# A change to a kernel

A Trainium2 kernel in raw Bass. Each change is traced through the code before it is run; then its result is given, and at the end why.

## The inputs

The reference program's inputs, by name, type and shape:

~~~text
x: float32 [128, 32, 256]
ctx_768: float32 [128, 257, 192]
L0_xattn_Wq: float32 [256, 512]
L0_xattn_Wk: float32 [192, 512]
L0_xattn_Wv: float32 [192, 512]
L0_xattn_Wo: float32 [512, 256]
L0_xattn_bo: float32 [256]
L0_attn_ln_g: float32 [256]
L0_attn_ln_b: float32 [256]
L0_attn_Wx: float32 [256, 256]
L0_attn_Ww: float32 [256, 256]
L0_attn_bw: float32 [256]
L0_attn_Wk: float32 [256, 256]
L0_attn_Wv: float32 [256, 256]
L0_attn_Wr: float32 [256, 256]
L0_attn_Wo: float32 [256, 256]
L0_ffn_U1: float32 [256, 64]
L0_ffn_V1: float32 [64, 1024]
L0_ffn_b1: float32 [1024]
L0_ffn_U2: float32 [1024, 64]
L0_ffn_V2: float32 [64, 256]
L0_ffn_b2: float32 [256]
~~~

## The kernel

This version passes the check below. Parts that the changes do not touch are left out, as marked.

~~~python
from contextlib import ExitStack
import concourse.bass as bass
import concourse.mybir as mybir
import numpy as np
F32 = mybir.dt.float32
F32R = mybir.dt.float32r
U8 = mybir.dt.uint8
ACT = mybir.ActivationFunctionType
ALU = mybir.AluOpType
AX = mybir.AxisListType
B, S, D = 128, 32, 256
L, C = 257, 192
H, DH = 8, 64
INNER = H * DH
F, R = 1024, 64
G = 8
NG = B // G
T = G * S
P = 128
LP = L + 1
LT = 2
SCALE = DH ** -0.5
EPS = 1e-5
A_MIN = 2.0 ** -25
BLK = 8
NB = S // BLK
RING = 3
BANKS = 4
PREP, HERE, POST, FFN, END = 1, 0, -1, -2, -3
FILL1 = [["Sq", "Qf", "WV"], ["O2"], [], ["Qa0"], [], ["Qa1", "H0"], ["Qb"], ["Sp", "H2"]]
FILL2 = [[], ["Y3", "Y1", "XT"], ["q0", "q2", "Y2", "XT2"], ["z", "q1", "XT3"], ["q3", "k", "Pf"], ["r"], ["v"],
         ["TP"]]
NEXT, OLD, OLDER = NG - 1, NG - 2, NG - 3
ENDING = {(NG, 0): [("Sq", OLD), ("WV", NEXT), ("Qf", OLDER)], (NG, 1): [("O2", OLD), ("Y3", OLDER), ("Y1", NEXT)],
          (NG, 2): [("Y2", OLD), ("XT2", NEXT)], (NG, 3): [("z", NEXT)], (NG, 4): [("k", NEXT), ("XT3", OLD)],
          (NG, 5): [("r", NEXT), ("Pf", OLD)], (NG, 6): [("v", NEXT), ("H0", OLD)],
          (NG, 7): [("H2", OLD), ("Qf", OLD), ("Sp", NEXT)],
          (NG + 1, 0): [("Sq", NEXT), ("Y3", OLD), ("O2", NEXT)], (NG + 1, 2): [("Y2", NEXT)],
          (NG + 1, 3): [("XT3", NEXT)], (NG + 1, 4): [("Pf", NEXT)], (NG + 1, 5): [("H0", NEXT)],
          (NG + 1, 7): [("H2", NEXT), ("Qf", NEXT), ("Y3", NEXT)]}
BEGINNING = {1: ["XT"], 2: ["q0", "q2", "q1", "q3"], 3: ["Qa0"], 5: ["Qa1"], 6: ["Qb"]}
BUSY = {("Y2", OLD): 4, ("XT2", NEXT): 5, ("H2", OLD): 2, ("Y3", OLD): 1, ("O2", NEXT): 3, ("Y2", NEXT): 9,
        ("XT3", NEXT): 1, ("Pf", NEXT): 1, ("H2", NEXT): 3, ("Qf", NEXT): 1}
TILES = {"WV": ["WV0", "WV1"]}
# ... lines 45 to 48 left out
SHIFT = {"XT": PREP, "TP": HERE}
# ... lines 50 to 54 left out
FIRST, LAST = -1, NG + 1
# ... lines 56 to 69 left out
def bank_table():
    table = {}
    for i in range(FIRST, LAST + 1):
        for b in range(G):
            for part in fills(i, b):
                for name, g in part:
                    for n in TILES.get(name, [name]):
                        k = len(table)
                        table[n, g] = (k % BANKS, k // BANKS + 1)
    return table
BANK = bank_table()
HATS = 9
DECAYS = 5
class Chain:
    def __init__(self, engine, sem):
        self.engine, self.sem, self.k = engine, sem, 0
    def sign(self, instruction):
        instruction.then_inc(self.sem, 1)
        self.k += 1
        return self.k
    def need(self, k):
        self.engine.wait_ge(self.sem, k)
    def link(self, instruction):
        self.need(self.sign(instruction))
def build(nc, a, out):
    with ExitStack() as ctx:
        def sb(name, shape, dt=F32):
            return ctx.enter_context(nc.sbuf_tensor(name, shape, dt))
        def ps(name, shape):
            return ctx.enter_context(nc.psum_tensor(name, shape, F32))
        def sem(name):
            return ctx.enter_context(nc.semaphore(name))
        wq_h, wq_l = (sb(n, [P, 2, INNER], F32R) for n in ("wq_h", "wq_l"))
        wk = sb("wk", [P, 4, C])
        wv_w = sb("wv", [P, 2, H, DH])
        wo_h, wo_l = (sb(n, [P, 4, D], F32R) for n in ("wo_h", "wo_l"))
        w2_h, w2_l = (sb(n, [P, 3, 2, D], F32R) for n in ("w2_h", "w2_l"))
        wz_h, wz_l = (sb(n, [P, 2, D], F32R) for n in ("wz_h", "wz_l"))
        wo2_h, wo2_l = (sb(n, [P, 2, D], F32R) for n in ("wo2_h", "wo2_l"))
        u1, u2 = sb("u1", [P, 2, 2 * R]), sb("u2", [P, 8, R])
        v1, v2 = sb("v1", [P, F]), sb("v2", [P, D])
        bo, b2 = sb("bo", [P, D]), sb("b2", [P, D])
        vecs = sb("vecs", [P, 14])
        ident = sb("ident", [P, P])
        mask = sb("mask", [P, P], U8)
        head = sb("head", [P, 2, 2, H])
        same = sb("same", [P, G])
        diag = sb("diag", [P, S])
        raw_t = [sb(f"raw_t{i}", [P, 2, LP]) for i in range(RING)]
        raw_n = [sb(f"raw_n{i}", [P, LT, C]) for i in range(RING)]
# ... lines 120 to 125 left out
        psp = sb("psp", [P, G, S])
# ... lines 127 to 136 left out
        xn1, xt2 = sb("xn1", [P, 2, D]), sb("xt2", [P, 2, T])
        xt2_h, xt2_l = (sb(n, [P, 2, T], F32R) for n in ("xt2_h", "xt2_l"))
        at, kt, rt_, vt = (sb(n, [P, 2, T]) for n in ("at", "kt", "rt", "vt"))
        su, inv = sb("su", [P, 2 * T]), sb("inv", [P, 2 * T])
        tot, itot, pr = sb("tot", [P, T // 2]), sb("itot", [P, T // 4]), sb("pr", [P, T // 4, 4])
        wb, cf = sb("wb", [P, T // 16, NB]), sb("cf", [P, T // 16, 9])
        ke, rhat = sb("ke", [P, 2 * T]), sb("rhat", [P, 2 * T])
        khat = sb("khat", [P, NB * (2 * T + BLK)])
        s2 = sb("s2", [P, 8, P])
        o2_h, o2_l = (sb(n, [P, 2, T], F32R) for n in ("o2_h", "o2_l"))
        xn2, xt3 = sb("xn2", [P, 2, D]), sb("xt3", [P, 2, T])
        pf, qf = sb("pf", [P, T]), sb("qf", [P, T])
        hid = sb("hid", [P, 8, T])
        ob = sb("ob", [P, 2, D])
        wxt_raw, ww_raw, tail_t = hid[:, 0:2], hid[:, 2:4], hid[:, 4].rearrange("p (c b) -> p c b", c=2)
        vt_all = hid[:, 5:7].rearrange("p c t -> p (c t)")
        raw_w = qk[1][:].rearrange("p b s -> p (b s)")
        w2_raw, wo_raw, wo2_raw = raw_w[:, 0:1536], raw_w[:, 1536:2560], raw_w[:, 2560:3072]
        wq_raw = khat[:, 0:1024]
        mask_raw, bw_raw = hid[:, 7, 0:P], hid[:, 7, P:P + 2]
        scores = ps("scores", [P, 2, 512])
        ptp = ps("ptp", [P, LT, 256])
        acc = ps("acc", [P, 2, 256])
        gb = [ps(f"gb{i}", [P, 2, 256]) for i in range(BANKS)]
        wq_in, wk_in, id_in, small_in, wb_in, x_in, xb_in, vsp_in, vt_out, out_done = (
            sem(n) for n in ("wq_in", "wk_in", "id_in", "small_in", "wb_in", "x_in", "xb_in", "vsp_in", "vt_out",
                             "out_done"))
        ctxt_in = [sem(f"ctxt_in{i}") for i in range(RING)]
        ctxn_in = [sem(f"ctxn_in{i}") for i in range(RING)]
        bank_filled = [sem(f"bank_filled{i}") for i in range(BANKS)]
        bank_drained = [sem(f"bank_drained{i}") for i in range(BANKS)]
        names = ("half_ready zeros_ready small_ready scores_ready nmax_ready exp_ready probs_ready pt_ready ptev_ready "
                 "acc_ready pc_ready ptm_ready var0_ready var1_ready var2_ready rstd0_ready rstd1_ready rstd2_ready xn0_ready xn1_ready xn2_ready xb_ready ob_ready "
                 "wq_ready weights_ready wz_h_ready xt1_h_ready xt2_h_ready xt2_l_ready o_h_ready o2_h_ready tanh_ready dec_ready hat_ready dve_chain").split()
        s = {n: sem(n) for n in names}
        x_v = a["x"].rearrange("(g t p) d -> g p t d", g=NG, p=P)
        out_v = out.rearrange("(g t p) d -> g p t d", g=NG, p=P)
        ctxt_v, ctxn_v = a["ctx_t"], a["ctx_n"]
        scratch = nc.dram_tensor("tail_values", [B, INNER], F32, kind="Internal").ap()
        SMALL = [(mask_raw, a["mask"]), (bw_raw, a["bw"]), (head[:], a["head"]), (same[:], a["same"]),
                 (diag[:], a["diag"]), (vecs[:, 0:2], a["ln_g"]), (vecs[:, 2:4], a["ln_b"]),
                 (vecs[:, 6:14], a["b1"])]
        WEIGHTS = [(wv_w[:], a["wv"]), (tail_t, a["ctx_tail"]), (bo[:], a["bo"]), (wo_raw, a["wo"].rearrange("p c d -> p (c d)")),
                   (wxt_raw, a["wxt"]), (ww_raw, a["ww"]), (w2_raw[:, 0:512], a["wk2"].rearrange("p c d -> p (c d)")), (w2_raw[:, 512:1024], a["wv2"].rearrange("p c d -> p (c d)")),
                   (w2_raw[:, 1024:1536], a["wr2"].rearrange("p c d -> p (c d)")), (wo2_raw, a["wo2"].rearrange("p c d -> p (c d)")), (u1[:], a["u1"]), (v1[:], a["v1"]),
                   (u2[:], a["u2"]), (v2[:], a["v2"]), (b2[:], a["b2"])]
        W_S, W_B = 16 * len(SMALL), 16 * len(WEIGHTS)
        block = ctx.enter_context(nc.Block())
        @block.sync
        def _(sp):
            def load_t(n):
                if n >= RING:
                    sp.wait_ge(s["scores_ready"], 2 * (n - RING + 1))
                sp.dma_start(raw_t[n % RING][:], ctxt_v[n]).then_inc(ctxt_in[n % RING], 16)
            def load_n(n):
                if n >= RING:
                    sp.wait_ge(s["acc_ready"], 3 * (n - RING + 1))
                sp.dma_start(raw_n[n % RING][:], ctxn_v[n]).then_inc(ctxn_in[n % RING], 16)
            def load_x(g):
                if g > 0:
                    sp.wait_ge(s["xn0_ready"], g)
                sp.dma_start(xin[:], x_v[g]).then_inc(x_in, 16)
            def load_xb(g):
                if g > 0:
                    bank, k = BANK["Y1", g - 1]
                    sp.wait_ge(bank_drained[bank], k)
                sp.dma_start(xb[:], x_v[g]).then_inc(xb_in, 16)
            def load_tail_values(g):
                if g == 0:
                    sp.wait_ge(s["zeros_ready"], 1)
                    sp.wait_ge(vt_out, 16)
                else:
                    bank, k = BANK["WV1", g - 1]
                    sp.wait_ge(bank_filled[bank], k)
                for h in range(H):
                    cols = slice(h * DH, (h + 1) * DH)
                    for half in range(2):
                        sp.dma_start(vsp[half * 64 + h:half * 64 + 64:H, cols], scratch[g * G:(g + 1) * G, cols])\
                            .then_inc(vsp_in, 16)
            def store(g):
                bank, k = BANK["Y3", g]
                sp.wait_ge(bank_drained[bank], k)
                sp.dma_start(out_v[g], ob[:]).then_inc(out_done, 16)
            load_x(0)
            sp.dma_start(ident[:], a["ident"]).then_inc(id_in, 16)
            sp.dma_start(wk[:], a["wk"]).then_inc(wk_in, 16)
            load_t(0)
# ... lines 224 to 230 left out
            for i in range(0, LAST + 2):
                for b in range(G):
# ... lines 233 to 241 left out
                    if n + RING < B:
                        load_t(n + RING)
                        load_n(n + RING)
            sp.wait_ge(out_done, 16 * NG)
        @block.tensor
        def _(pe):
            mm = nc.tensor.matmul
            def tile(name, g):
                bank, k = BANK[name, g]
                if k > 1:
                    pe.wait_ge(bank_drained[bank], k - 1)
                return gb[bank]
            def done(name, g, last):
                last.then_inc(bank_filled[BANK[name, g][0]], 1)
            def drained(name, g):
                bank, k = BANK[name, g]
                pe.wait_ge(bank_drained[bank], k)
            def terms(out_, factors):
                products = [(w, x) for (w_h, w_l), (x_h, x_l) in factors
                            for w, x in ((w_h, x_h), (w_l, x_h), (w_h, x_l))]
                for k, (w, x) in enumerate(products):
                    last = mm(out_, w, x, start=k == 0, stop=k == len(products) - 1)
                return last
            def turn(name, g):
                x_, ready = {"XT": (xn0, "xn0_ready"), "XT2": (xn1, "xn1_ready"), "XT3": (xn2, "xn2_ready")}[name]
                out_ = tile(name, g)
                pe.wait_ge(s[ready], g + 1)
                for t in range(2):
                    for c in range(2):
                        last = nc.tensor.transpose(out_[:, c, t * P:(t + 1) * P], x_[:, t, c * P:(c + 1) * P],
                                                   ident[:])
                done(name, g, last)
            def q(p, g):
                out_ = tile(f"q{p}", g)
                drained("XT", g)
                if g == 0 and p == 0:
                    pe.wait_ge(s["wq_ready"], 1)
                p_ = slice(p * P, (p + 1) * P)
                last = terms(out_[:, 0], [((wq_h[:, c, p_], wq_l[:, c, p_]), (xt1_h[:, c], xt1_l[:, c]))
                                          for c in range(2)])
                done(f"q{p}", g, last)
            def qk_wide(j, g):
                even, odd = tile(f"Qa{j}e", g), tile(f"Qa{j}o", g)
                drained(f"q{j}", g)
                drained(f"q{j + 2}", g)
                if g == 0 and j == 0:
                    pe.wait_ge(wk_in, 16)
                for k in range(2):
                    p = j + 2 * k
                    last_even = mm(even[:, k], wk[0:64, p, 0:P], qs[0:64, p], start=True, stop=True)
                    last_odd = mm(odd[:, k], wk[64:128, p, 0:P], qs[64:128, p], start=True, stop=True)
                done(f"Qa{j}e", g, last_even)
                done(f"Qa{j}o", g, last_odd)
            def qk_rest(g):
                even, odd = tile("Qbe", g), tile("Qbo", g)
                for j in range(2):
                    for k in range(2):
                        p, half = j + 2 * k, slice(64 * k, 64 * k + 64)
                        last_even = mm(even[half, j], wk[0:64, p, P:C], qs[0:64, p], start=True, stop=True)
                        last_odd = mm(odd[half, j], wk[64:128, p, P:C], qs[64:128, p], start=True, stop=True)
                done("Qbe", g, last_even)
                done("Qbo", g, last_odd)
# ... lines 304 to 317 left out
            def turn_probs(n):
                pe.wait_ge(s["probs_ready"], n + 1)
                if n > 0:
                    pe.wait_ge(s["ptev_ready"], n)
                for r in range(2):
                    for t in range(LT):
                        last = nc.tensor.transpose(ptp[:, t, r * P:(r + 1) * P],
                                                   probs[n % 2][:, r, t * P:(t + 1) * P], ident[:])
                last.then_inc(s["pt_ready"], 1)
# ... lines 327 to 340 left out
            def tail_values():
                out_ = tile("VT", 0)
                pe.wait_ge(wb_in, W_B)
                flat = out_[:].rearrange("p c t -> p (c t)")
                mm(flat, tail_t[:, 0], wv_w[:, 0].rearrange("p h d -> p (h d)"), start=True, stop=False)
                last = mm(flat, tail_t[0:64, 1], wv_w[0:64, 1].rearrange("p h d -> p (h d)"), start=False, stop=True)
                done("VT", 0, last)
            def wz_product():
                out_ = tile("WZ", 0)
                pe.wait_ge(wb_in, W_B)
                for i in range(2):
                    for j in range(2):
                        last = mm(out_[:, i], wxt_raw[:, j, i * P:(i + 1) * P], ww_raw[:, j], start=j == 0,
                                  stop=j == 1)
                done("WZ", 0, last)
            def turn_tails(g):
                out_ = tile("TP", g)
                pe.wait_ge(s["ptm_ready"], (g + 1) * G)
                for r in range(2):
                    last = mm(out_[:, 0, 0:S], ptm[g % 2][:, r].rearrange("p a b h -> p (a b h)"), diag[:],
                              start=r == 0, stop=r == 1)
                done("TP", g, last)
            def wv(g):
                out_ = [tile("WV0", g), tile("WV1", g)]
                pe.wait_ge(s["pc_ready"], (g + 1) * G)
                def head(h, w, x_, start=False, stop=False):
                    return mm(out_[h // 4][64 * (h % 2):64 * (h % 2) + 64, h % 4 // 2], w, x_, start=start, stop=stop)
# ... lines 368 to 370 left out
                drained("TP", g)
                pe.wait_ge(vsp_in, 256 * (g + 1))
                for i in range(2):
                    for h in pairs[i]:
# ... lines 375 to 382 left out
            def y1(g):
                out_ = tile("Y1", g)
                drained("WV1", g)
                if g == 0:
                    pe.wait_ge(s["weights_ready"], 1)
                for t in range(2):
                    t_ = slice(t * P, (t + 1) * P)
                    last = terms(out_[:, t], [((o_h[:, p, t_], o_l[:, p, t_]), (wo_h[:, p], wo_l[:, p]))
                                              for p in range(4)])
                done("Y1", g, last)
            def project(name, g):
                w_h, w_l = {"z": (wz_h, wz_l), "k": (w2_h[:, 0], w2_l[:, 0]), "r": (w2_h[:, 2], w2_l[:, 2])}[name]
                out_ = tile(name, g)
                if name == "z":
                    pe.wait_ge(s["xt2_l_ready"], g + 1)
                    if g == 0:
                        drained("WZ", 0)
                for o in range(2):
                    o_ = slice(o * P, (o + 1) * P)
                    last = terms(out_[:, o], [((w_h[:, c, o_], w_l[:, c, o_]), (xt2_h[:, c], xt2_l[:, c]))
                                              for c in range(2)])
                done(name, g, last)
            def v(g):
                out_ = tile("v", g)
                for t in range(2):
                    t_ = slice(t * P, (t + 1) * P)
                    last = terms(out_[:, t], [((xt2_h[:, c, t_], xt2_l[:, c, t_]), (w2_h[:, 1, c], w2_l[:, 1, c]))
                                              for c in range(2)])
                done("v", g, last)
            def s_tiles(c, g):
                even, odd = tile(f"S{2 * c}", g), tile(f"S{2 * c + 1}", g)
                pe.wait_ge(s["hat_ready"], HATS * (g + 1))
                for t in range(2):
                    t_ = slice(t * P, (t + 1) * P)
# ... lines 417 to 426 left out
            def o2_(g):
                out_ = tile("O2", g)
                drained("S3", g)
                drained("v", g)
                for j in range(8):
                    t, h = j // 4, j % 4
                    r0 = 64 * (h % 2)
                    last = mm(out_[r0:r0 + 64, h // 2, t * P:(t + 1) * P], vt[:, t, h * 64:(h + 1) * 64], s2[:, j],
                              start=True, stop=True)
                done("O2", g, last)
            def y2(g):
                out_ = tile("Y2", g)
                drained("O2", g)
                for t in range(2):
                    t_ = slice(t * P, (t + 1) * P)
                    last = terms(out_[:, t], [((o2_h[:, c, t_], o2_l[:, c, t_]), (wo2_h[:, c], wo2_l[:, c]))
                                              for c in range(2)])
                done("Y2", g, last)
            def pf_(g):
                out_ = tile("Pf", g)
                drained("XT3", g)
                for c in range(2):
                    last = mm(out_[:, 0], u1[:, c], xt3[:, c], start=c == 0, stop=c == 1)
                done("Pf", g, last)
            def hidden(i, g):
                even, odd = tile(f"H{i}", g), tile(f"H{i + 1}", g)
                drained("Pf", g)
                for c in range(2):
                    f = (2 * i + 2 * c) * P
                    last_even = mm(even[:, c], v1[0:64, f:f + P], pf[0:64], start=True, stop=True)
                    last_odd = mm(odd[:, c], v1[64:128, f + P:f + 2 * P], pf[64:128], start=True, stop=True)
                done(f"H{i}", g, last_even)
                done(f"H{i + 1}", g, last_odd)
            def qf_(g):
                out_ = tile("Qf", g)
                drained("H3", g)
                for c in range(8):
                    r0 = 64 * (c % 2)
                    last = mm(out_[r0:r0 + 64, 0], u2[:, c], hid[:, c], start=c < 2, stop=c > 5)
                done("Qf", g, last)
            def y3(g):
                out_ = tile("Y3", g)
                drained("Qf", g)
                for t in range(2):
                    last = mm(out_[:, t], qf[:, t * P:(t + 1) * P], v2[:], start=True, stop=True)
                done("Y3", g, last)
            steps = {"WV": wv, "Y1": y1, "v": v, "O2": o2_, "Y2": y2, "Pf": pf_, "Qf": qf_, "Y3": y3,
                     "TP": turn_tails, "VT": lambda g: tail_values(), "WZ": lambda g: wz_product()}
            for n in ("XT", "XT2", "XT3"):
                steps[n] = lambda g, n=n: turn(n, g)
            for n in "zkr":
                steps[n] = lambda g, n=n: project(n, g)
            for i in range(4):
                steps[f"q{i}"] = lambda g, i=i: q(i, g)
            steps["Sp"], steps["Sq"] = lambda g: s_tiles(0, g), lambda g: s_tiles(1, g)
            for j in range(2):
                steps[f"Qa{j}"] = lambda g, j=j: qk_wide(j, g)
            steps["Qb"] = qk_rest
            for i in (0, 2):
                steps[f"H{i}"] = lambda g, i=i: hidden(i, g)
            def stay_busy(count):
                pe.wait_ge(s["exp_ready"], 2 * B)
                for k in range(count):
                    mm(scores[:, 0, 0:256], ident[:], v1[:, 0:256], start=True, stop=True)
            pe.wait_ge(id_in, 16)
            for i in range(FIRST, LAST + 1):
                for b in range(G):
                    n = i * G + b
                    before, behind = fills(i, b)
                    if 0 <= n < B:
                        turn_probs(n)
                    if 0 <= n + 1 < B:
                        score(n + 1)
# ... lines 500 to 508 left out
        def _(act):
            go = nc.scalar.activation
            def wait_tile(name, g):
                bank, k = BANK[name, g]
                act.wait_ge(bank_filled[bank], k)
                return gb[bank]
            def drain(name, g, last):
                last.then_inc(bank_drained[BANK[name, g][0]], 1)
            def exps(n):
                act.wait_ge(s["nmax_ready"], n + 1)
                if n > 1:
                    act.wait_ge(s["ptm_ready"], n - 1)
                for r in range(2):
                    go(probs[n % 2][:, r, 0:L], scores[:, r, 0:L], ACT.Exp, bias=nmax[:, r:r + 1],
                       accum_out=rsum[:, r:r + 1]).then_inc(s["exp_ready"], 1)
            def pt_out(n):
                act.wait_ge(s["pt_ready"], n + 1)
                go(pt[:], ptp[:], ACT.Copy).then_inc(s["ptev_ready"], 1)
            def pc_out(n):
                act.wait_ge(s["acc_ready"], 3 * n + 3)
                b = n % G
                go(pc[:, :, b * S:(b + 1) * S],
                   acc[:].rearrange("p c (h s) -> p (c h) s", h=H)[:, 0:H + H // 2], ACT.Copy)\
                    .then_inc(s["pc_ready"], 1)
            def step(name, g):
                if name in ("Y1", "Y2", "Y3", "TP") or name[0] == "S":
                    return
                for n in TILES.get(name, [name]):
                    t = wait_tile(n, g)
                    if n == "XT":
                        go(xt1_h[:], t[:], ACT.Copy).then_inc(s["xt1_h_ready"], 1)
                    elif n == "XT2":
                        for c in range(2):
                            last = go(xt2[:, c], t[:, c], ACT.Identity, scale=vecs[:, c:c + 1],
                                      bias=vecs[:, 2 + c:3 + c])
                        drain(n, g, last)
                        bank, k = BANK["XT2", g]
                        act.wait_ge(bank_drained[bank], k)
                        go(xt2_h[:], xt2[:], ACT.Copy).then_inc(s["xt2_h_ready"], 1)
                    elif n == "XT3":
                        drain(n, g, go(xt3[:], t[:], ACT.Copy))
                    elif n[0] == "q":
                        drain(n, g, go(qs[:, int(n[1])], t[:, 0], ACT.Copy, scale=SCALE))
                    elif n[:2] in ("Qa", "Qb"):
                        of_batch = "p k (b s) -> p k b s"
                        if n[1] == "a":
                            h = 2 * int(n[2]) + (n[3] == "o")
                            to = qk[g % 2][:, :, 0:256].rearrange("p b (k h s) -> p k h b s", k=2, s=S)[:, :, h]
                        else:
                            to = qk[g % 2][:, :, 256:384].rearrange("p b (j o s) -> p o j b s", o=2, s=S)                                [:, int(n[2] == "o")]
                        drain(n, g, go(to, t[:].rearrange(of_batch, b=G), ACT.Copy))
                    elif n[:2] == "WV":
                        go(o_h[:, 2 * int(n[2]):2 * int(n[2]) + 2], t[:], ACT.Copy).then_inc(s["o_h_ready"], 1)
                    elif n == "VT":
                        drain(n, g, go(vt_all, t[:].rearrange("p c t -> p (c t)"), ACT.Copy))
                    elif n == "WZ":
                        go(wz_h[:], t[:], ACT.Copy).then_inc(s["wz_h_ready"], 1)
                    elif n == "z":
                        for c in range(2):
                            last = go(at[:, c], t[:, c], ACT.Tanh, scale=0.5, bias=vecs[:, 4 + c:5 + c])
                        last.then_inc(s["tanh_ready"], 1)
                        act.wait_ge(s["tanh_ready"], 2 * g + 1)
                        drain(n, g, go(at[:], at[:], ACT.Copy, scale=-0.5, bias=0.5))
                    elif n == "r":
                        go(rt_[:], t[:], ACT.Tanh, scale=0.5).then_inc(s["tanh_ready"], 1)
                        act.wait_ge(s["tanh_ready"], 2 * g + 2)
                        drain(n, g, go(rt_[:], rt_[:], ACT.Copy, scale=0.5, bias=0.5))
                    elif n == "k":
                        drain(n, g, go(kt[:], t[:], ACT.Copy))
                    elif n == "v":
                        drain(n, g, go(vt[:], t[:], ACT.Copy))
                    elif n == "O2":
                        go(o2_h[:], t[:], ACT.Copy).then_inc(s["o2_h_ready"], 1)
                    elif n == "Pf":
                        drain(n, g, go(pf[:], t[:, 0], ACT.Copy))
                    elif n[0] == "H":
                        i = int(n[1])
                        for c in range(2):
                            f = 4 * (i // 2) + 2 * c + i % 2
                            last = go(hid[:, f], t[:, c], ACT.Gelu_apprx_tanh, bias=vecs[:, 6 + f:7 + f])
                        drain(n, g, last)
                    elif n == "Qf":
                        drain(n, g, go(qf[:], t[:, 0], ACT.Copy))
            act.dma_start(wq_raw, a["wq"].rearrange("p c d -> p (c d)")).then_inc(wq_in, 16)
            for dst, src in SMALL:
                act.dma_start(dst, src).then_inc(small_in, 16)
            act.wait_ge(s["half_ready"], 1)
            go(warm[:], half[:], ACT.Exp)
            act.wait_ge(s["xn0_ready"], 1)
            act.dma_start(xin[:], x_v[1]).then_inc(x_in, 16)
            for i in range(FIRST, LAST + 1):
                for b in range(G):
# ... lines 601 to 604 left out
                    if i == 0 and b == 3:
                        act.wait_ge(s["weights_ready"], 1)
                    if 0 <= n < B:
                        pt_out(n)
# ... lines 609 to 612 left out
                    if i == 0 and b == 3:
                        bank, k = BANK["VT", 0]
                        act.wait_ge(bank_drained[bank], k)
                        act.dma_start(scratch, vt_all).then_inc(vt_out, 16)
                    if 0 <= n < B:
# ... lines 618 to 621 left out
        def _(dve):
# ... lines 623 to 626 left out
            def wait_tile(name, g):
                bank, k = BANK[name, g]
                dve.wait_ge(bank_filled[bank], k)
                return gb[bank]
            def drain(name, g, last):
                last.then_inc(bank_drained[BANK[name, g][0]], 1)
            def drained(name, g):
                bank, k = BANK[name, g]
                dve.wait_ge(bank_drained[bank], k)
            def norm_stats(x, ln):
                for t in range(2):
                    last = v_.bn_stats(stats[:, ln, t], x[:, t])
                link(last)
                for t in range(2):
                    last = v_.bn_aggr(mv[:, ln, t], stats[:, ln, t])
                link(last)
                v_.tensor_scalar(ve[:, ln], mv[:, ln, :, 1], EPS * EPS / (1.0 + EPS) if ln == 1 else EPS, None,
                                 ALU.add).then_inc(s[f"var{ln}_ready"], 1)
            def norm_apply(x, ln, g, xn_):
                dve.wait_ge(s[f"rstd{ln}_ready"], g + 1)
                for t in range(2):
                    last = v_.tensor_scalar(xn_[:, t], x[:, t], mv[:, ln, t, 0:1], rstd[:, ln, t:t + 1],
                                            ALU.subtract, ALU.mult)
                last.then_inc(s[f"xn{ln}_ready"], 1)
            def nmaxs(n):
                dve.wait_ge(s["scores_ready"], 2 * n + 2)
                v_.tensor_reduce(nmax[:], scores[:, :, 0:L], AX.X, ALU.max, negate=True)\
                    .then_inc(s["nmax_ready"], 1)
            def norm_probs(n):
                dve.wait_ge(s["exp_ready"], 2 * n + 2)
                link(v_.reciprocal(rinv[:], rsum[:]))
                p_ = probs[n % 2]
                v_.tensor_tensor(p_[:, :, 0:L], p_[:, :, 0:L],
                                 rinv[:].rearrange("p (r o) -> p r o", o=1).to_broadcast([P, 2, L]),
                                 ALU.mult).then_inc(s["probs_ready"], 1)
# ... lines 662 to 666 left out
            def decay(g, k, instruction):
                instruction.then_inc(s["dec_ready"], 1)
            def decayed(g, k):
                dve.wait_ge(s["dec_ready"], DECAYS * g + k)
            def step(n, g):
                if n == "ln0":
                    dve.wait_ge(x_in, 16 * (g + 1))
                    norm_stats(xin, 0)
                elif n == "xn0":
                    if g > 0:
                        bank, k = BANK["XT", g - 1]
                        dve.wait_ge(bank_filled[bank], k)
                    norm_apply(xin, 0, g, xn0)
                elif n == "xn1":
                    norm_apply(x12[g % 2], 1, g, xn1)
                elif n == "xn2":
                    norm_apply(x12[g % 2], 2, g, xn2)
                elif n == "XT":
                    t = wait_tile(n, g)
                    dve.wait_ge(s["xt1_h_ready"], g + 1)
                    drain(n, g, v_.tensor_tensor(xt1_l[:], t[:], xt1_h[:].bitcast(F32), ALU.subtract))
                elif n == "XT2":
                    dve.wait_ge(s["xt2_h_ready"], g + 1)
                    v_.tensor_tensor(xt2_l[:], xt2[:], xt2_h[:].bitcast(F32), ALU.subtract)\
                        .then_inc(s["xt2_l_ready"], 1)
                elif n[:2] == "WV":
                    j = int(n[2])
                    t = wait_tile(n, g)
                    dve.wait_ge(s["o_h_ready"], 2 * g + j + 1)
                    j_ = slice(2 * j, 2 * j + 2)
                    drain(n, g, v_.tensor_tensor(o_l[:, j_], t[:], o_h[:, j_].bitcast(F32), ALU.subtract))
                elif n == "O2":
                    t = wait_tile(n, g)
                    dve.wait_ge(s["o2_h_ready"], g + 1)
                    drain(n, g, v_.tensor_tensor(o2_l[:], t[:], o2_h[:].bitcast(F32), ALU.subtract))
                elif n == "WZ":
                    t = wait_tile(n, g)
                    dve.wait_ge(s["wz_h_ready"], 1)
                    drain(n, g, v_.tensor_tensor(wz_l[:], t[:], wz_h[:].bitcast(F32), ALU.subtract))
                elif n == "psp":
# ... lines 707 to 710 left out
                elif n == "Y1":
                    dve.wait_ge(s["xb_ready"], g + 1)
                    t = wait_tile(n, g)
                    drain(n, g, v_.tensor_tensor(x12[g % 2][:], t[:], xb[:], ALU.add))
# ... lines 715 to 721 left out
                elif n == "Y3":
                    dve.wait_ge(s["ob_ready"], g + 1)
                    t = wait_tile(n, g)
                    drain(n, g, v_.tensor_tensor(ob[:], t[:], ob[:], ALU.add))
# ... lines 726 to 748 left out
                    need(marks["i2"])
                    decay(g, 4, v_.tensor_tensor(pr[:], inv[:].rearrange("p (m h j) -> p m h j", h=2, j=4)[:, :, 1],
                                                 halves[:, :, 1:2].to_broadcast([P, T // 4, 4]), ALU.mult))
                elif n == "cf":
                    v_.tensor_copy(cf[:, :, 0:9:4], firsts[:, :, 1:NB])
                    link(v_.tensor_tensor(wb[:].rearrange("p n (q o) -> p (n q) o", o=1), halves[:, :, 0:1],
                                          halves[:, :, 1:2], ALU.mult))
                    link(v_.tensor_tensor(cf[:, :, 3:8:4], wb[:, :, 1:3], firsts[:, :, 2:4], ALU.mult))
                    decay(g, 5, v_.tensor_tensor(cf[:, :, 6:7], wb[:, :, 1:2], cf[:, :, 7:8], ALU.mult))
            GAPS = [[["psp-1"], [], ["S2-2", "S3-2", "WV0-1", "WV1-1"]],
                    [[], [], ["O2-2", "Y3-3", "Y1-1"]],
                    [["XT+1", "xn1-1"], [], []],
                    [["Y2-2"], ["XT2-1", "xn2-2"], []],
                    [[], ["su-1"], ["i0-1", "i1-1", "i2-1", "ti-1"]],
                    [["ln0+2"], ["pr-1", "cf-1"], []],
                    [["xn0+2"], [], []],
                    [[], [], ["S0-1", "S1-1"]]]
            def gap(i, b, k):
                for item in GAPS[b][k]:
                    n, g = item[:-2], i + int(item[-2:])
                    if 0 <= g < NG:
                        step(n, g)
            v_.memset(half[:], -0.5).then_inc(s["half_ready"], 1)
            step("ln0", 0)
            step("xn0", 0)
            def split(raw, hi, lo, then=None):
                link(v_.tensor_copy(hi, raw))
                last = v_.tensor_tensor(lo, raw, hi.bitcast(F32), ALU.subtract)
                if then is not None:
                    last.then_inc(then, 1)
            def constants():
                dve.wait_ge(s["wq_ready"], 1)
                v_.memset(vsp[:], 0.0).then_inc(s["zeros_ready"], 1)
                v_.memset(s2[:], 0.0)
                v_.memset(su[:], 1.0)
                v_.memset(inv[:], 1.0)
                v_.memset(khat[:], 0.0)
                dve.wait_ge(small_in, W_S)
                v_.tensor_copy(mask[:], mask_raw)
                v_.tensor_scalar(vecs[:, 4:6], bw_raw, 0.5, None, ALU.mult)
                v_.tensor_scalar(vecs[:, 0:2], vecs[:, 0:2], (1.0 + EPS) ** -0.5, None, ALU.mult)\
                    .then_inc(s["small_ready"], 1)
                dve.wait_ge(s["small_ready"], 1)
            whole, of_three = "p c d -> p (c d)", "p w c d -> p (w c d)"
            w2_parts = [x[:].rearrange(of_three) for x in (w2_h, w2_l)]
            dve.wait_ge(wq_in, 16)
            split(wq_raw, wq_h[:].rearrange(whole), wq_l[:].rearrange(whole), s["wq_ready"])
            for i in range(FIRST, LAST + 2):
                for b in range(G):
# ... lines 798 to 806 left out
                        constants()
                    if (i, b) == (0, 0):
                        dve.wait_ge(wb_in, W_B)
                        split(w2_raw[:, 0:1024], *(x[:, 0:1024] for x in w2_parts))
                    if (i, b) == (0, 1):
                        split(wo_raw, wo_h[:].rearrange(whole), wo_l[:].rearrange(whole))
                    if (i, b) == (0, 2):
                        split(w2_raw[:, 1024:1536], *(x[:, 1024:1536] for x in w2_parts))
                        split(wo2_raw, wo2_h[:].rearrange(whole), wo2_l[:].rearrange(whole), s["weights_ready"])
                    if (i, b) == (0, 5):
                        step("WZ", 0)
        @block.gpsimd
        def _(pool):
            p_ = nc.gpsimd
            def drained(name, g):
                bank, k = BANK[name, g]
                pool.wait_ge(bank_drained[bank], k)
            def tail_column(n):
                g, b = n // G, n % G
                pool.wait_ge(s["probs_ready"], n + 1)
                if b == 0 and g > 1:
                    bank, k = BANK["TP", g - 2]
                    pool.wait_ge(bank_filled[bank], k)
                p_.tensor_tensor(ptm[g % 2][:, :, :, b],
                                 probs[n % 2][:, :, L - 1:L].rearrange("p r (o u) -> p r o u", o=1)
                                 .to_broadcast([P, 2, 2, H]), head[:], ALU.mult).then_inc(s["ptm_ready"], 1)
            def hat(n, g):
# ... lines 834 to 840 left out
                if n == "k0":
                    drained("k", g)
                    pool.wait_ge(s["dec_ready"], decays + 1)
                    i = p_.tensor_tensor(own[:, :, :, 0:4], k_[:, :, :, 0], su_[:, :, :, 0], ALU.mult)
                elif n == "k1":
# ... lines 846 to 848 left out
                elif n == "k2":
                    pool.wait_ge(s["dec_ready"], decays + 3)
                    pool.wait_ge(s["hat_ready"], done + 2)
                    i = p_.tensor_tensor(own[:, :, :, 4:8], ke[:].rearrange(of_block, q=NB, h=2, j=4)[:, :, :, 1],
                                         itot[:].rearrange("p (n q o) -> p q n o", q=NB, o=1)
                                         .to_broadcast([P, NB, T // 16, 4]), ALU.mult)
                elif n == "k3":
                    pool.wait_ge(s["hat_ready"], done + 1)
                    i = p_.tensor_tensor(ke[:].rearrange(of_block, q=NB, h=2, j=4)[:, :, :, 0], own[:, :, :, 0:4],
                                         tot[:].rearrange("p (n q h) -> p q n h", q=NB, h=2)[:, :, :, 1:2]
                                         .to_broadcast([P, NB, T // 16, 4]), ALU.mult)
                elif n[0] == "x":
                    q = int(n[1])
                    pool.wait_ge(s["dec_ready"], decays + 5)
                    pool.wait_ge(s["hat_ready"], done + 4)
                    n_blocks = "p (n i) -> p n i"
                    i = p_.tensor_tensor(
# ... lines 866 to 870 left out
                else:
                    h = int(n[1])
                    drained("r", g)
                    pool.wait_ge(s["dec_ready"], decays + 4)
                    factor = pr[:] if h else inv[:].rearrange(by_half, h=2, j=4)[:, :, 0]
                    i = p_.tensor_tensor(rhat[:].rearrange(by_half, h=2, j=4)[:, :, h],
                                         rt_[:].rearrange("p c t -> p (c t)").rearrange(by_half, h=2, j=4)[:, :, h],
                                         factor, ALU.mult)
                i.then_inc(s["hat_ready"], 1)
            def rows(x):
                return x[:].rearrange("p (o d) -> p o d", o=1).to_broadcast([P, 2, D])
            def residual(g):
                if g == 0:
                    pool.wait_ge(wb_in, W_B)
                pool.wait_ge(xb_in, 16 * (g + 1))
                p_.tensor_tensor(xb[:], xb[:], rows(bo), ALU.add).then_inc(s["xb_ready"], 1)
            def residual2(g):
                drained("Y2", g)
                if g > 0:
                    pool.wait_ge(out_done, 16 * g)
                p_.tensor_tensor(ob[:], x12[g % 2][:], rows(b2), ALU.add).then_inc(s["ob_ready"], 1)
            def rstds(ln, g):
                pool.wait_ge(s[f"var{ln}_ready"], g + 1)
                p_.tensor_tensor(rstd[:, ln], ve[:, ln], half[:], ALU.pow).then_inc(s[f"rstd{ln}_ready"], 1)
            STEPS = [[[], []], [[], ["ln1-1"]], [[], []], [["ln2-2"], []], [[], ["xb+0"]],
                     [["ln0+2", "k0-1", "k1-1"], ["k2-1", "k3-1", "x1-1", "x2-1", "x3-1"]], [[], ["r0-1", "r1-1"]],
                     [[], ["ob-2"]]]
            def part(i, b, k):
                for item in STEPS[b][k]:
                    name, g = item[:-2], i + int(item[-2:])
                    if 0 <= g < NG:
                        if name[:2] == "ln":
                            rstds(int(name[2]), g)
                        elif name == "xb":
                            residual(g)
                        elif name == "ob":
                            residual2(g)
                        else:
                            hat(name, g)
# ... lines 910 to 919 left out
def causal_mask():
    t = np.arange(P)
    key, query = t[:, None], t[None, :]
    return ((key // S == query // S) & (key <= query)).astype(np.float32)
def chunks(w, p=P):
    return np.ascontiguousarray(w.reshape(-1, p, w.shape[-1]).transpose(1, 0, 2))
def kernel(x, ctx_768, L0_xattn_Wq, L0_xattn_Wk, L0_xattn_Wv, L0_xattn_Wo, L0_xattn_bo, L0_attn_ln_g,
# ... lines 927 to 943 left out
    u1 = chunks(np.asarray(L0_ffn_U1))
    v1, v2 = np.asarray(L0_ffn_V1), np.asarray(L0_ffn_V2)
# ... lines 946 to 950 left out
    def column(v):
        return np.ascontiguousarray(np.asarray(v).reshape(-1, P).T)
    def rows(v):
        return np.ascontiguousarray(np.broadcast_to(np.asarray(v), (P, D)))
# ... lines 955 to 968 left out
    a = {n: nc.dram_tensor(f"in_{n}", v.shape, mybir.dt.from_np(v.dtype), kind="ExternalInput").ap()
         for n, v in arrays.items()}
    out = nc.dram_tensor("out", (B * S, D), F32, kind="ExternalOutput").ap()
# ... lines 972 to 975 left out
~~~

## The check

Each version is built for the chip and then run in the instruction-level simulator with its race detector on. The run must end, and the outputs must be finite and agree with the reference within bounds. A version can fail by a data race, a semaphore race, a deadlock, NaN or inf, wrong values, a read of memory that it has not written, or a refusal by the build. The simulator fills memory that was never written with NaN and refuses most reads of bytes that still belong to an earlier tile.

## Change 1, to the kernel above

~~~diff
--- before.py
+++ after.py
@@ -31,7 +31,7 @@
 FILL2 = [[], ["Y3", "Y1", "XT"], ["q0", "q2", "Y2", "XT2"], ["z", "q1", "XT3"], ["q3", "k", "Pf"], ["r"], ["v"],
          ["TP"]]
 NEXT, OLD, OLDER = NG - 1, NG - 2, NG - 3
-ENDING = {(NG, 0): [("Sq", OLD), ("WV", NEXT), ("Qf", OLDER)], (NG, 1): [("O2", OLD), ("Y3", OLDER), ("Y1", NEXT)],
+ENDING = {(NG, 0): [("Sq", OLD), ("Qf", OLDER), ("WV", NEXT)], (NG, 1): [("O2", OLD), ("Y3", OLDER), ("Y1", NEXT)],
           (NG, 2): [("Y2", OLD), ("XT2", NEXT)], (NG, 3): [("z", NEXT)], (NG, 4): [("k", NEXT), ("XT3", OLD)],
           (NG, 5): [("r", NEXT), ("Pf", OLD)], (NG, 6): [("v", NEXT), ("H0", OLD)],
           (NG, 7): [("H2", OLD), ("Qf", OLD), ("Sp", NEXT)],
@@ -106,8 +106,10 @@
         w2_h, w2_l = (sb(n, [P, 3, 2, D], F32R) for n in ("w2_h", "w2_l"))
         wz_h, wz_l = (sb(n, [P, 2, D], F32R) for n in ("wz_h", "wz_l"))
         wo2_h, wo2_l = (sb(n, [P, 2, D], F32R) for n in ("wo2_h", "wo2_l"))
-        u1, u2 = sb("u1", [P, 2, 2 * R]), sb("u2", [P, 8, R])
-        v1, v2 = sb("v1", [P, F]), sb("v2", [P, D])
+        u2 = sb("u2", [P, 8, R])
+        u1_h, u1_l = (sb(n, [P, 2, 2 * R], F32R) for n in ("u1_h", "u1_l"))
+        v1_h, v1_l = (sb(n, [P, F], F32R) for n in ("v1_h", "v1_l"))
+        v2_h, v2_l = (sb(n, [P, D], F32R) for n in ("v2_h", "v2_l"))
         bo, b2 = sb("bo", [P, D]), sb("b2", [P, D])
         vecs = sb("vecs", [P, 14])
         ident = sb("ident", [P, P])
@@ -144,8 +146,9 @@
         khat = sb("khat", [P, NB * (2 * T + BLK)])
         s2 = sb("s2", [P, 8, P])
         o2_h, o2_l = (sb(n, [P, 2, T], F32R) for n in ("o2_h", "o2_l"))
-        xn2, xt3 = sb("xn2", [P, 2, D]), sb("xt3", [P, 2, T])
-        pf, qf = sb("pf", [P, T]), sb("qf", [P, T])
+        xn2 = xn1
+        xt3_h, xt3_l = (sb(n, [P, 2, T], F32R) for n in ("xt3_h", "xt3_l"))
+        pf_h, pf_l, qf_h, qf_l = (sb(n, [P, T], F32R) for n in ("pf_h", "pf_l", "qf_h", "qf_l"))
         hid = sb("hid", [P, 8, T])
         ob = sb("ob", [P, 2, D])
         wxt_raw, ww_raw, tail_t = hid[:, 0:2], hid[:, 2:4], hid[:, 4].rearrange("p (c b) -> p c b", c=2)
@@ -153,6 +156,8 @@
         raw_w = qk[1][:].rearrange("p b s -> p (b s)")
         w2_raw, wo_raw, wo2_raw = raw_w[:, 0:1536], raw_w[:, 1536:2560], raw_w[:, 2560:3072]
         wq_raw = khat[:, 0:1024]
+        v1_raw = s2[:].rearrange("p t q -> p (t q)")
+        u1_raw, v2_raw = ke[:, 0:256], ke[:, 256:512]
         mask_raw, bw_raw = hid[:, 7, 0:P], hid[:, 7, P:P + 2]
         scores = ps("scores", [P, 2, 512])
         ptp = ps("ptp", [P, LT, 256])
@@ -167,7 +172,7 @@
         bank_drained = [sem(f"bank_drained{i}") for i in range(BANKS)]
         names = ("half_ready zeros_ready small_ready scores_ready nmax_ready exp_ready probs_ready pt_ready ptev_ready "
                  "acc_ready pc_ready ptm_ready var0_ready var1_ready var2_ready rstd0_ready rstd1_ready rstd2_ready xn0_ready xn1_ready xn2_ready xb_ready ob_ready "
-                 "wq_ready weights_ready wz_h_ready xt1_h_ready xt2_h_ready xt2_l_ready o_h_ready o2_h_ready tanh_ready dec_ready hat_ready dve_chain").split()
+                 "wq_ready v1_ready xt3_h_ready pf_h_ready qf_h_ready weights_ready wz_h_ready xt1_h_ready xt2_h_ready xt2_l_ready o_h_ready o2_h_ready tanh_ready dec_ready hat_ready dve_chain").split()
         s = {n: sem(n) for n in names}
         x_v = a["x"].rearrange("(g t p) d -> g p t d", g=NG, p=P)
         out_v = out.rearrange("(g t p) d -> g p t d", g=NG, p=P)
@@ -178,8 +183,8 @@
                  (vecs[:, 6:14], a["b1"])]
         WEIGHTS = [(wv_w[:], a["wv"]), (tail_t, a["ctx_tail"]), (bo[:], a["bo"]), (wo_raw, a["wo"].rearrange("p c d -> p (c d)")),
                    (wxt_raw, a["wxt"]), (ww_raw, a["ww"]), (w2_raw[:, 0:512], a["wk2"].rearrange("p c d -> p (c d)")), (w2_raw[:, 512:1024], a["wv2"].rearrange("p c d -> p (c d)")),
-                   (w2_raw[:, 1024:1536], a["wr2"].rearrange("p c d -> p (c d)")), (wo2_raw, a["wo2"].rearrange("p c d -> p (c d)")), (u1[:], a["u1"]), (v1[:], a["v1"]),
-                   (u2[:], a["u2"]), (v2[:], a["v2"]), (b2[:], a["b2"])]
+                   (w2_raw[:, 1024:1536], a["wr2"].rearrange("p c d -> p (c d)")), (wo2_raw, a["wo2"].rearrange("p c d -> p (c d)")), (u1_raw, a["u1"].rearrange("p c r -> p (c r)")), (v1_raw, a["v1"]),
+                   (u2[:], a["u2"]), (v2_raw, a["v2"]), (b2[:], a["b2"])]
         W_S, W_B = 16 * len(SMALL), 16 * len(WEIGHTS)
         block = ctx.enter_context(nc.Block())
         @block.sync
@@ -445,16 +450,18 @@
             def pf_(g):
                 out_ = tile("Pf", g)
                 drained("XT3", g)
-                for c in range(2):
-                    last = mm(out_[:, 0], u1[:, c], xt3[:, c], start=c == 0, stop=c == 1)
+                if g == 0:
+                    pe.wait_ge(s["v1_ready"], 1)
+                last = terms(out_[:, 0], [((u1_h[:, c], u1_l[:, c]), (xt3_h[:, c], xt3_l[:, c])) for c in range(2)])
                 done("Pf", g, last)
             def hidden(i, g):
                 even, odd = tile(f"H{i}", g), tile(f"H{i + 1}", g)
                 drained("Pf", g)
                 for c in range(2):
                     f = (2 * i + 2 * c) * P
-                    last_even = mm(even[:, c], v1[0:64, f:f + P], pf[0:64], start=True, stop=True)
-                    last_odd = mm(odd[:, c], v1[64:128, f + P:f + 2 * P], pf[64:128], start=True, stop=True)
+                    for k, (w, x) in enumerate(((v1_h, pf_h), (v1_l, pf_h), (v1_h, pf_l))):
+                        last_even = mm(even[:, c], w[0:64, f:f + P], x[0:64], start=k == 0, stop=k == 2)
+                        last_odd = mm(odd[:, c], w[64:128, f + P:f + 2 * P], x[64:128], start=k == 0, stop=k == 2)
                 done(f"H{i}", g, last_even)
                 done(f"H{i + 1}", g, last_odd)
             def qf_(g):
@@ -468,7 +475,8 @@
                 out_ = tile("Y3", g)
                 drained("Qf", g)
                 for t in range(2):
-                    last = mm(out_[:, t], qf[:, t * P:(t + 1) * P], v2[:], start=True, stop=True)
+                    t_ = slice(t * P, (t + 1) * P)
+                    last = terms(out_[:, t], [((qf_h[:, t_], qf_l[:, t_]), (v2_h[:], v2_l[:]))])
                 done("Y3", g, last)
             steps = {"WV": wv, "Y1": y1, "v": v, "O2": o2_, "Y2": y2, "Pf": pf_, "Qf": qf_, "Y3": y3,
                      "TP": turn_tails, "VT": lambda g: tail_values(), "WZ": lambda g: wz_product()}
@@ -487,7 +495,7 @@
             def stay_busy(count):
                 pe.wait_ge(s["exp_ready"], 2 * B)
                 for k in range(count):
-                    mm(scores[:, 0, 0:256], ident[:], v1[:, 0:256], start=True, stop=True)
+                    mm(scores[:, 0, 0:256], ident[:], wv_w[:, 0, 0:4].rearrange("p h d -> p (h d)"), start=True, stop=True)
             pe.wait_ge(id_in, 16)
             for i in range(FIRST, LAST + 1):
                 for b in range(G):
@@ -546,7 +554,7 @@
                         act.wait_ge(bank_drained[bank], k)
                         go(xt2_h[:], xt2[:], ACT.Copy).then_inc(s["xt2_h_ready"], 1)
                     elif n == "XT3":
-                        drain(n, g, go(xt3[:], t[:], ACT.Copy))
+                        go(xt3_h[:], t[:], ACT.Copy).then_inc(s["xt3_h_ready"], 1)
                     elif n[0] == "q":
                         drain(n, g, go(qs[:, int(n[1])], t[:, 0], ACT.Copy, scale=SCALE))
                     elif n[:2] in ("Qa", "Qb"):
@@ -580,7 +588,7 @@
                     elif n == "O2":
                         go(o2_h[:], t[:], ACT.Copy).then_inc(s["o2_h_ready"], 1)
                     elif n == "Pf":
-                        drain(n, g, go(pf[:], t[:, 0], ACT.Copy))
+                        go(pf_h[:], t[:, 0], ACT.Copy).then_inc(s["pf_h_ready"], 1)
                     elif n[0] == "H":
                         i = int(n[1])
                         for c in range(2):
@@ -588,7 +596,7 @@
                             last = go(hid[:, f], t[:, c], ACT.Gelu_apprx_tanh, bias=vecs[:, 6 + f:7 + f])
                         drain(n, g, last)
                     elif n == "Qf":
-                        drain(n, g, go(qf[:], t[:, 0], ACT.Copy))
+                        go(qf_h[:], t[:, 0], ACT.Copy).then_inc(s["qf_h_ready"], 1)
             act.dma_start(wq_raw, a["wq"].rearrange("p c d -> p (c d)")).then_inc(wq_in, 16)
             for dst, src in SMALL:
                 act.dma_start(dst, src).then_inc(small_in, 16)
@@ -678,9 +686,21 @@
                         dve.wait_ge(bank_filled[bank], k)
                     norm_apply(xin, 0, g, xn0)
                 elif n == "xn1":
+                    if g > 1:
+                        bank, k = BANK["XT3", g - 2]
+                        dve.wait_ge(bank_filled[bank], k)
                     norm_apply(x12[g % 2], 1, g, xn1)
                 elif n == "xn2":
+                    bank, k = BANK["XT2", min(g + 1, NG - 1)]
+                    dve.wait_ge(bank_filled[bank], k)
                     norm_apply(x12[g % 2], 2, g, xn2)
+                elif n in ("XT3", "Pf", "Qf"):
+                    t = wait_tile(n, g)
+                    t = t[:] if n == "XT3" else t[:, 0]
+                    hi, lo, ready = {"XT3": (xt3_h, xt3_l, "xt3_h_ready"), "Pf": (pf_h, pf_l, "pf_h_ready"),
+                                     "Qf": (qf_h, qf_l, "qf_h_ready")}[n]
+                    dve.wait_ge(s[ready], g + 1)
+                    drain(n, g, v_.tensor_tensor(lo[:], t, hi[:].bitcast(F32), ALU.subtract))
                 elif n == "XT":
                     t = wait_tile(n, g)
                     dve.wait_ge(s["xt1_h_ready"], g + 1)
@@ -755,11 +775,11 @@
                                           halves[:, :, 1:2], ALU.mult))
                     link(v_.tensor_tensor(cf[:, :, 3:8:4], wb[:, :, 1:3], firsts[:, :, 2:4], ALU.mult))
                     decay(g, 5, v_.tensor_tensor(cf[:, :, 6:7], wb[:, :, 1:2], cf[:, :, 7:8], ALU.mult))
-            GAPS = [[["psp-1"], [], ["S2-2", "S3-2", "WV0-1", "WV1-1"]],
+            GAPS = [[["psp-1"], [], ["S2-2", "S3-2", "Qf-3", "WV0-1", "WV1-1"]],
                     [[], [], ["O2-2", "Y3-3", "Y1-1"]],
                     [["XT+1", "xn1-1"], [], []],
                     [["Y2-2"], ["XT2-1", "xn2-2"], []],
-                    [[], ["su-1"], ["i0-1", "i1-1", "i2-1", "ti-1"]],
+                    [["XT3-2"], ["su-1"], ["i0-1", "i1-1", "i2-1", "ti-1", "Pf-2"]],
                     [["ln0+2"], ["pr-1", "cf-1"], []],
                     [["xn0+2"], [], []],
                     [[], [], ["S0-1", "S1-1"]]]
@@ -779,7 +799,6 @@
             def constants():
                 dve.wait_ge(s["wq_ready"], 1)
                 v_.memset(vsp[:], 0.0).then_inc(s["zeros_ready"], 1)
-                v_.memset(s2[:], 0.0)
                 v_.memset(su[:], 1.0)
                 v_.memset(inv[:], 1.0)
                 v_.memset(khat[:], 0.0)
@@ -813,6 +832,12 @@
                     if (i, b) == (0, 2):
                         split(w2_raw[:, 1024:1536], *(x[:, 1024:1536] for x in w2_parts))
                         split(wo2_raw, wo2_h[:].rearrange(whole), wo2_l[:].rearrange(whole), s["weights_ready"])
+                    if (i, b) == (0, 3):
+                        split(u1_raw, *(x[:].rearrange("p c r -> p (c r)") for x in (u1_h, u1_l)))
+                        split(v2_raw, v2_h[:], v2_l[:])
+                        split(v1_raw, v1_h[:], v1_l[:], s["v1_ready"])
+                        dve.wait_ge(s["v1_ready"], 1)
+                        v_.memset(s2[:], 0.0)
                     if (i, b) == (0, 5):
                         step("WZ", 0)
         @block.gpsimd
~~~

### Trace

1. Diff, in order.
   - ENDING at (NG,0) becomes Sq, Qf, WV.
   - u1, v1, v2 become F32R high/low pairs.
   - xn2 becomes an alias of xn1. xt3, pf and qf become pairs.
   - v1_raw lies on s2; u1_raw and v2_raw lie on ke. The weight DMAs go there.
   - Semaphores v1_ready, xt3_h_ready, pf_h_ready and qf_h_ready are added.
   - Pf, H and Y3 use three-term products. `stay_busy` reads wv_w.
   - ScalarE writes the high halves of XT3, Pf and Qf and no longer drains those banks. VectorE now drains them in `step`.
   - xn1 and xn2 gain waits.
   - GAPS gains Qf-3, XT3-2 and Pf-2.
   - The s2 memset moves to (0,3), after new splits.

2. Space and operands. Removed, in bytes per partition: u1 1024, v1 4096, v2 1024, xn2 2048, xt3 2048, pf and qf 2048, in all 12288. Added: 2048 + 8192 + 2048 + 4096 + 4096 = 20480. Growth is 8 KiB; the total cannot be formed because declarations are left out. The subtractions for XT3, Pf and Qf take one PSUM input and one SBUF input on VectorE, which is allowed.

3. Start-up aliases. Is v1_raw overwritten by the s2 memset too early? At (0,3) VectorE runs `split(v1_raw, ..., s["v1_ready"])`, then `dve.wait_ge(s["v1_ready"], 1)`, then the memset. It already passed `dve.wait_ge(wb_in, W_B)` at (0,0), so all DMAs have landed. ke is first written by the pool for g=0 at i=1, b=5, behind dec_ready counts that VectorE makes after (0,3). TensorE's first Pf waits `v1_ready`. No fault here.

4. The xn1/xn2 alias. At i, b=2, VectorE writes xn1 for g=i-1, after `BANK["XT3", g - 2]` is filled, so the transposes of xn2 for i-3 are finished. At i, b=3, xn2 for g=i-2 waits for XT2 of g+1=i-1, which FILL2[2] issues earlier than XT3 in FILL2[3]. For g=1 the preceding xn1 reader is XT2 of g=0, whose completion VectorE learned through xt2_h_ready. At the end, g=NG-1 waits for XT2 of min(NG, NG-1)=NG-1, filled at (NG,2). The overwritten data has always been read.

5. XT3 and Pf handoff. ScalarE waits for the fill, writes xt3_h and increments xt3_h_ready; VectorE waits for that count g+1 before its own PSUM read, then drains. The two readers cannot meet in one bank. `drained("XT3", g)` then covers both halves for TensorE. The next ScalarE write of xt3_h follows the fill of the next XT3, and the skill's TensorE page says matmuls complete in program order, so Pf has read it.

6. Can the new VectorE waits block in the ending? At (NG,4) VectorE reaches Pf-2 with g=NG-2, while TensorE issues Pf OLD at (NG,5). Tiles run z, k, XT3, r, Pf. Pf's bank was last used by z, drained by ScalarE. XT3 is drained by VectorE at gap 0 of b=4, ahead of Pf-2. TensorE therefore arrives, and VectorE continues.

7. Qf in a middle trip. FILL1[0] orders Sq, Qf, WV, giving tiles S2, S3, Qf, WV0, WV1. VectorE handles "S2-2", "S3-2", "Qf-3", "WV0-1", "WV1-1" in the same order. WV1 reuses S2's bank, already drained. At (NG,0) the reordered ENDING gives the same sequence for g=NG-3. Consistent there.

8. Qf for OLD=NG-2 is not at b=0 but at (NG,7): `("H2", OLD), ("Qf", OLD), ("Sp", NEXT)`. VectorE reaches "Qf-3" for g=NG-2 only when i=NG+1, b=0, gap 2. What lies between? In TensorE order the tiles after Qf are S0, S1 from Sp at (NG,7), then S2, S3 from `("Sq", NEXT)` at (NG+1,0). The bank table is `k % BANKS` with BANKS=4. If Qf has index k, then S0=k+1, S1=k+2, S2=k+3 and S3=k+4. S3 shares Qf's bank, one use later.
   `s_tiles(1, g)` begins with `even, odd = tile(f"S{2 * c}", g), tile(f"S{2 * c + 1}", g)`. For S3, `tile` waits on bank_drained for its bank until Qf's use is drained. This wait stands before any of the matmuls that fill S2 and S3.

9. Who drains Qf of NG-2? ScalarE now only does `.then_inc(s["qf_h_ready"], 1)`; the drain is VectorE's `drain(n, g, v_.tensor_tensor(lo[:], ...))`. VectorE, at (NG,7) gap 2, does S0-1 and S1-1 for NG-1, which TensorE can fill. At (NG+1,0) gap 2 it takes `"S2-2", "S3-2", "Qf-3"` with g = NG-1, NG-1, NG-2. So S2 and S3 of NG-1 come before Qf of NG-2 on its in-order queue.
   Could the S step go ahead without the fill? Its body is left out. ScalarE's `step` returns for names beginning with S, so the drain of these banks is VectorE's, and it must read scores that TensorE has filled. The fill of S2 and S3 comes from `s_tiles(1, NG-1)`, which stands at the S3 `tile` wait.
   Thus TensorE waits for VectorE to drain Qf, and VectorE waits for TensorE to fill S2. Neither queue can move.

10. Can the left-out parts undo the count? `fills` is left out, but the printed `bank_table` walks it in TensorE's order, and ENDING lists Qf immediately before Sp, with Sq next in line. The XT-type and attention work is over at i=NG. Before the change ScalarE drained Qf without needing S2 or S3, so the same tile order was free of the cycle. The diff adds only GAPS entries for the new drains, so nothing moves Qf earlier for this group.

11. Remaining place: Qf for NEXT at (NG+1,7) is drained by VectorE at i=NG+2, b=0, which exists because its loop runs to `LAST + 2` exclusive. Y3 NEXT then waits for it and VectorE takes it at b=1. That part is sound.

12. Weighing. The aliases and semaphore handoffs close. The circular wait in steps 8 and 9 is set by static program order and should occur on every schedule, near the end of the run. The forecast is a hang: TensorE at the S3 bank of the last group and VectorE at S2 of the same group. Unseen lines leave a small doubt.

Verdict before the run: it deadlocks (chance of passing: 6 in 100).

### Result

The version deadlocked.

~~~text
DeadlockException: Deadlock detected!
simulate(): machine quiescent with 20 timeline(s) still parked — deadlock:
  core 0 I-10658: parked on SemWait { wait: SyncWait { sync_type: semaphore, id: 116, ant_name: Some("bank_filled0"), wait_mode: sem_ge_imm, wait_value: Some(135), wait_reg: None }, receive_overhead_ns: 8 }
  core 0 I-13016: parked on SemWait { wait: SyncWait { sync_type: semaphore, id: 117, ant_name: Some("bank_filled1"), wait_mode: sem_ge_imm, wait_value: Some(134), wait_reg: None }, receive_overhead_ns: 7 }
[cut]
~~~

## Trying a fix

Steps 8 and 9 found it. I-13016's wait, bank_filled1 for 134, is VectorE's for S2 of NEXT, tile 533; I-10658's, bank_filled0 for 135, is ScalarE's for O2 of NEXT, tile 536. Qf of OLD must follow Sq, as VectorE's list does; moving it in ENDING supplies that.

~~~diff
--- before.py
+++ after.py
@@ -35,6 +35,6 @@
           (NG, 2): [("Y2", OLD), ("XT2", NEXT)], (NG, 3): [("z", NEXT)], (NG, 4): [("k", NEXT), ("XT3", OLD)],
           (NG, 5): [("r", NEXT), ("Pf", OLD)], (NG, 6): [("v", NEXT), ("H0", OLD)],
-          (NG, 7): [("H2", OLD), ("Qf", OLD), ("Sp", NEXT)],
-          (NG + 1, 0): [("Sq", NEXT), ("Y3", OLD), ("O2", NEXT)], (NG + 1, 2): [("Y2", NEXT)],
+          (NG, 7): [("H2", OLD), ("Sp", NEXT)],
+          (NG + 1, 0): [("Sq", NEXT), ("Qf", OLD), ("Y3", OLD), ("O2", NEXT)], (NG + 1, 2): [("Y2", NEXT)],
           (NG + 1, 3): [("XT3", NEXT)], (NG + 1, 4): [("Pf", NEXT)], (NG + 1, 5): [("H0", NEXT)],
           (NG + 1, 7): [("H2", NEXT), ("Qf", NEXT), ("Y3", NEXT)]}
~~~

The tail becomes S0, S1, S2, S3, Qf, Y3, O2. Qf then reuses the bank of S0, which VectorE drains earlier, and XT3 of NEXT reuses the bank of Qf, drained before it. Tile totals and space stay the same. TensorE issues Y3 directly after Qf, and VectorE drains Qf without needing Y3. The left-out loop lines and the unsimulated last steps, such as the final Qf and Y3, are the remaining risk, which looks small. Chance of passing: 90 in 100.

The patched version passed the check.

The pass confirms that the order of Qf of `OLD` against S2 and S3 closed the cycle; it was not run on a chip. The patch cures it. It gives up the place of Qf before Sp, so no S tile stands between Qf and Y3 in TensorE's order any more. "Qf of OLD must follow Sq" is too strong: VectorE could instead take Qf-3 before S2 and S3 at (NG+1,0), with `ENDING` unchanged.

## Why change 1 failed

The code decides this: an in-order queue must not wait on a fill that itself needs a drain placed later on that queue. The rule comes from `k % BANKS` together with `tile`, which asks for the drain of a bank's former use before any matmul of the step.

In the passing kernel ScalarE drained Qf, and it skips S tiles, so that drain never stood behind a wait for S2.

A chip would hang too: these are the program's own waits.

The trace in hindsight. Steps 8 and 9 decided it, with the right cause. Step 10 is false in "The XT-type and attention work is over at i=NG": `ENDING` still holds ("WV", NEXT) at (NG,0), ("XT2", NEXT) at (NG,2) and ("XT3", OLD) at (NG,4). The conclusion stands, since none of these falls between Qf of `OLD` and Sq of `NEXT`. Step 9 inferred VectorE's wait for S2 from a left-out body, and step 10 left `fills` unseen; the parked wait that matches S2's use supports both, and so does the pass of the patched version, which changes only that order. TensorE's place at S3 stays likely, its line being cut.

To carry over. When the drain of a rotating bank moves to another engine's in-order queue, recheck every issue order, a special ending order too: for each new drain, see whether an earlier wait on that queue needs, directly or through other queues, work that stands behind a wait for that drain. Here that work was the fill of S2, which is issued behind the wait for the bank of S3.
